# A change to a kernel

A Trainium2 kernel in Tile for eight cores. Each change is traced through the code before it is run; then its result is given, and at the end why.

## The inputs

From the reference program:

~~~python
kernel_name = 'mk_perceiver_d1_seqx_r4_47a45c'
~~~

The reference program's inputs, by name, type and shape, before any split over the cores:

~~~text
x: bfloat16 [16, 64, 256]
ctx_1024: bfloat16 [16, 256, 256]
L0_xattn_Wq: bfloat16 [256, 256]
L0_xattn_bq: bfloat16 [256]
L0_xattn_Wk: bfloat16 [256, 256]
L0_xattn_bk: bfloat16 [256]
L0_xattn_Wv: bfloat16 [256, 256]
L0_xattn_bv: bfloat16 [256]
L0_xattn_Wo: bfloat16 [256, 256]
L0_xattn_bo: bfloat16 [256]
L0_attn_W_qkv: bfloat16 [768, 256]
L0_attn_b_qkv: bfloat16 [768]
L0_attn_W_lat: bfloat16 [16, 16]
L0_attn_b_lat: bfloat16 [16]
L0_attn_W_proj: bfloat16 [256, 256]
L0_attn_b_proj: bfloat16 [256]
L0_ffn_router_w: bfloat16 [256, 8]
L0_ffn_router_b: bfloat16 [8]
L0_ffn_expert_up: bfloat16 [8, 1024, 256]
L0_ffn_expert_down: bfloat16 [8, 256, 1024]
~~~

## The kernel

This version passes the check below.

~~~python
import numpy as np
import ml_dtypes
import concourse.bass as bass
import concourse.tile as tile
from concourse import mybir
BF = mybir.dt.bfloat16
F32 = mybir.dt.float32
ACT = mybir.ActivationFunctionType
ALU = mybir.AluOpType
AX = mybir.AxisListType
NK = 256.0
EPS = 1e-5
NP = 3
MS, MA = 36.57, 0.4286
def input_shard_spec():
    ax = ("core_a", "core_b", "hbm")
    return {"x": (ax, None, None), "ctx_1024": (ax, None, None)}
def _window_counts():
    s, w = 64, 7
    half = w // 2
    cnt = np.zeros((s, s), np.float64)
    for i in range(s):
        a, b = max(0, i - half), min(s, i + half + 1)
        for k in range(a, b):
            cnt[i, k] += 1
        pad = w - (b - a)
        if pad > 0:
            cnt[i, s - 1 if a == 0 else 0] += pad
    return cnt
def _consts():
    bf = ml_dtypes.bfloat16
    p = np.arange(128)
    parts = {}
    parts["ident"] = np.eye(128)
    e = np.zeros((128, 2, 128))
    for c in range(2):
        e[p % 32 == c, c, :] = -1.0
    parts["E"] = e.reshape(128, 256)
    e2 = np.zeros((128, 2, 2, 64))
    for b in range(2):
        for c in range(2):
            e2[p % 32 == 16 * b + 2 * c, b, c, :] = -1.0
    parts["E2"] = e2.reshape(128, 256)
    q = np.arange(64)
    isel = np.zeros((2, 64, 2, 64))
    isel[:, q, :, q] = 1.0
    parts["isel"] = isel.reshape(128, 128)
    cnt = _window_counts()
    lm = np.where(cnt > 0, np.log(np.maximum(cnt, 1)), -30000.0)
    hi = lm.astype(bf).astype(np.float64)
    lo = np.where(cnt > 0, lm - hi, 0.0)
    parts["lm"] = np.tile(np.concatenate([hi, lo], 0), (1, 2))
    parts["bm"] = (p[:, None] // 16 == np.arange(8)[None, :]).astype(np.float64)
    off, cols, o = {}, [], 0
    for k, v in parts.items():
        off[k] = o
        o += v.shape[1]
        cols.append(v)
    off["ident"] = 0
    cb = np.concatenate(cols, 1).astype(np.float32).astype(bf)
    cf = np.zeros((128, 4), np.float32)
    cf[:, 0] = np.where((p // 16) % 2 == 0, 0.25, 0.0)
    cf[:, 1] = np.where((p // 16) % 2 == 1, 0.25, 0.0)
    return cb, off, cf
def kernel(tc, ins, outs):
    nc = tc.nc
    v, a, pe, gp = nc.vector, nc.scalar, nc.tensor, nc.gpsimd
    out = outs[0]
    cb_np, off, cf_np = _consts()
    cb_d = nc.inline_tensor(cb_np, name="cb_const")
    cf_d = nc.inline_tensor(cf_np, name="cf_const")
    with tc.sbuf_pool(name="w", bufs=1) as wp, tc.sbuf_pool(name="t", bufs=2) as tp, \
            tc.psum_pool(name="big", bufs=5) as bigp, tc.psum_pool(name="sm", bufs=2) as smp, \
            tc.psum_pool(name="res", bufs=1) as resp:
        def big(shape, dt=F32):
            return bigp.tile(shape, dt, tag="big", name="big")
        def sm(shape, dt=F32):
            return smp.tile(shape, dt, tag="sm", name="sm")
        x_sb = wp.tile([128, 256], BF, name="x_sb")
        nc.sync.dma_start(out=x_sb[:], in_=ins["x"].rearrange("b s d -> (b s) d"))
        ctxT = wp.tile([128, 2, 512], BF, name="ctxT")
        nc.sync.dma_start_transpose(out=ctxT[:], in_=ins["ctx_1024"].rearrange("b s d -> (b s) d"))
        def loadw(name, key, eng, n=2):
            t = wp.tile([128, n, 256], BF, name=name)
            src = ins[key] if key else ins["ctx_1024"].rearrange("b s d -> (b s) d")
            eng.dma_start(out=t[:], in_=src.rearrange("(c p) d -> p c d", p=128))
            return t
        cb = wp.tile([128, cb_np.shape[1]], BF, name="cb")
        cf = wp.tile([128, 4], F32, name="cf")
        bqr = wp.tile([1, 256], BF, name="bqr")
        nc.scalar.dma_start(out=cb[:, 0:128], in_=cb_d[:, 0:128])
        wq = loadw("wq", "L0_xattn_Wq", nc.scalar)
        wk = loadw("wk", "L0_xattn_Wk", nc.scalar)
        nc.sync.dma_start(out=cf[:], in_=cf_d[:, :])
        nc.sync.dma_start(out=bqr[:], in_=ins["L0_xattn_bq"][:].unsqueeze(0))
        ctxn = loadw("ctxn", None, nc.sync, 4)
        wv = loadw("wv", "L0_xattn_Wv", nc.sync)
        wqkv = loadw("wqkv", "L0_attn_W_qkv", nc.sync, 6)
        nc.sync.dma_start(out=cb[:, 128:], in_=cb_d[:, 128:])
        wo = wp.tile([128, 2, 256], BF, name="wo")
        for r in range(2):
            nc.sync.dma_start(out=wo[:, r, :], in_=ins["L0_xattn_Wo"].rearrange("(x r d) n -> r x d n", r=2, d=16)[r])
        ones = wp.tile([128, 256], BF, name="ones")
        v.memset(ones[:], 1.0)
        rows = wp.tile([128, 10, 256], BF, name="rows")
        v.memset(rows[:], 0.0)
        mhalf = wp.tile([128, 1], F32, name="mhalf")
        v.memset(mhalf[:], -0.5)
        ecst = wp.tile([128, 8], F32, name="ecst")
        v.memset(ecst[:], float(np.e))
        nkc = wp.tile([128, 1], BF, name="nkc")
        v.memset(nkc[:], -1.0 / NK)
        warm = wp.tile([128, 1], F32, name="warm")
        warm2 = wp.tile([128, 1], F32, name="warm2")
        gp.tensor_tensor(out=warm2[:], in0=ecst[:, 0:1], in1=mhalf[:], op=ALU.pow)
        def spin(ps, n):
            w = ps.shape[-1]
            for _ in range(n):
                pe.matmul(ps, lhsT=ones[:, 0:128], rhs=ones[:, 0:w], start=True, stop=True)
        wprojT = wp.tile([128, 2, 256], BF, name="wprojT")
        nc.sync.dma_start_transpose(out=wprojT[:], in_=ins["L0_attn_W_proj"][:, :])
        upT, dnT = [], []
        for e in range(8):
            u = wp.tile([128, 2, 1024], BF, name=f"up{e}")
            nc.sync.dma_start_transpose(out=u[:], in_=ins["L0_ffn_expert_up"][e])
            d = wp.tile([128, 8, 256], BF, name=f"dn{e}")
            nc.sync.dma_start_transpose(out=d[:], in_=ins["L0_ffn_expert_down"][e])
            upT.append(u)
            dnT.append(d)
        ident = cb[:, off["ident"]:off["ident"] + 128]
        E = cb[:, off["E"]:off["E"] + 256].rearrange("p (c k) -> p c k", c=2)
        E2 = cb[:, off["E2"]:off["E2"] + 256].rearrange("p (b c k) -> p b c k", b=2, c=2)
        isel = cb[:, off["isel"]:off["isel"] + 128]
        lm = cb[:, off["lm"]:off["lm"] + 128]
        bm = cb[:, off["bm"]:off["bm"] + 8]
        def layernorm(src, name):
            st = tp.tile([128, 6], F32, tag="st", name="st")
            v.bn_stats(out=st[:], in_=src)
            mv = tp.tile([128, 2], F32, tag="mv", name="mv")
            v.bn_aggr(out=mv[:], in_=st[:])
            ve = tp.tile([128, 1], F32, tag="ve", name="ve")
            v.tensor_scalar(out=ve[:], in0=mv[:, 1:2], scalar1=EPS, scalar2=None, op0=ALU.add)
            rs = tp.tile([128, 1], F32, tag="rs", name="rs")
            gp.tensor_tensor(out=rs[:], in0=ve[:], in1=mhalf[:], op=ALU.pow)
            xh = tp.tile([128, 256], BF, tag="xh", name="xh")
            v.tensor_scalar(out=xh[:], in0=src, scalar1=mv[:, 0:1], scalar2=rs[:], op0=ALU.subtract, op1=ALU.mult)
            ps = sm([128, 2, 128], BF)
            for c in range(2):
                pe.transpose(ps[:, c, :], xh[:, c * 128:(c + 1) * 128], ident)
            xT = wp.tile([128, 2, 128], BF, name=name)
            v.tensor_copy(out=xT[:], in_=ps[:])
            return xT
        order = tc.manual_schedule(engines={mybir.EngineType.PE, mybir.EngineType.Activation, mybir.EngineType.DVE, mybir.EngineType.Pool})
        order.__enter__()
        a.activation(warm[:], ones[:, 0:1], ACT.Relu)
        def wait_warm(n):
            idle = resp.tile([128, 512], F32, tag="res", name="res")
            spin(idle[:, 0:256], n)
        wait_warm(14)
        xT1 = layernorm(x_sb[:], "xT1")
        R = {k: i for i, k in enumerate(["bl", "bv", "bo", "aq", "ak", "av", "bp", "kl", "vl", "rb"])}
        gp.dma_start(out=rows[0:1, R["bv"], :], in_=ins["L0_xattn_bv"][:].unsqueeze(0))
        gp.dma_start(out=rows[0:1, R["aq"]:R["aq"] + 3, :], in_=ins["L0_attn_b_qkv"][:].rearrange("(a c d) -> a c d", a=1, c=3))
        gp.dma_start(out=rows[0:1, R["bl"], 0:128].rearrange("p (h d) -> p h d", d=16), in_=ins["L0_attn_b_lat"][:].unsqueeze(0).unsqueeze(0).to_broadcast([1, 8, 16]))
        wl = wp.tile([128, 16], BF, name="wl")
        gp.dma_start(out=wl[:], in_=ins["L0_attn_W_lat"][:, :].unsqueeze(0).to_broadcast([8, 16, 16]))
        for k, key in (("bo", "L0_xattn_bo"), ("bp", "L0_attn_b_proj")):
            gp.dma_start(out=rows[0:1, R[k], :], in_=ins[key][:].unsqueeze(0))
        gp.dma_start(out=rows[0:1, R["rb"], 0:8], in_=ins["L0_ffn_router_b"][:].unsqueeze(0))
        rw = wp.tile([128, 2, 8], BF, name="rw")
        gp.dma_start(out=rw[:], in_=ins["L0_ffn_router_w"].rearrange("(c p) e -> p c e", p=128))
        def row(k):
            return rows[:, R[k], :]
        def q_project(xT, wt, bias, name):
            ps = sm([128, 2, 128])
            for c in range(2):
                for kc in range(2):
                    pe.matmul(ps[:, c, :], lhsT=wt(kc, c), rhs=xT[:, kc, :], start=kc == 0, stop=False)
                pe.matmul(ps[:, c, :], lhsT=bias[:, c * 128:(c + 1) * 128], rhs=ones[0:bias.shape[0], 0:128], start=False, stop=True)
            q = wp.tile([128, 2, 2, 2, 64], BF, name=name)
            src = ps[:].rearrange("p c (b q) -> p c b q", b=2)
            v.tensor_scalar(out=q[:, :, :, 0, :], in0=src, scalar1=cf[:, 0:1], scalar2=None, op0=ALU.mult)
            a.activation(q[:, :, :, 1, :], src, ACT.Copy, scale=cf[:, 1:2])
            return q
        q1 = q_project(xT1, lambda kc, c: wq[:, kc, c * 128:(c + 1) * 128], bqr[:], "q1")
        kps = []
        for c in range(2):
            kps.append(big([128, 512]))
            for kc in range(2):
                pe.matmul(kps[c][:], lhsT=wk[:, kc, c * 128:(c + 1) * 128], rhs=ctxT[:, kc, :], start=kc == 0, stop=kc == 1)
        cs_ps = sm([128, 2, 2])
        for b in range(2):
            for c in range(2):
                for t in range(2):
                    pe.matmul(cs_ps[:, c, b:b + 1], lhsT=ctxn[:, b * 2 + t, c * 128:(c + 1) * 128], rhs=nkc[:], start=t == 0, stop=t == 1)
        csb = tp.tile([128, 2, 2], BF, name="csb")
        v.tensor_copy(out=csb[:], in_=cs_ps[:])
        wait_warm(1)
        mk_ps = sm([128, 2, 2])
        for c in range(2):
            for kc in range(2):
                pe.matmul(mk_ps[:, c, :], lhsT=wk[:, kc, c * 128:(c + 1) * 128], rhs=csb[:, kc, :], start=kc == 0, stop=kc == 1)
        mk = tp.tile([128, 2, 2], F32, name="mk")
        v.tensor_copy(out=mk[:], in_=mk_ps[:])
        kT = wp.tile([128, 2, 512], BF, name="kT")
        a.activation(kT[:, 0, 0:256], kps[0][:, 0:256], ACT.Identity, bias=mk[:, 0, 0:1])
        v.tensor_scalar(out=kT[:, 1, 0:256], in0=kps[1][:, 0:256], scalar1=mk[:, 1, 0:1], scalar2=None, op0=ALU.add)
        a.activation(kT[:, 0, 256:512], kps[0][:, 256:512], ACT.Identity, bias=mk[:, 0, 1:2])
        a.activation(kT[:, 1, 256:512], kps[1][:, 256:512], ACT.Identity, bias=mk[:, 1, 1:2])
        wait_warm(2)
        thl = [wp.tile([128, 4, 32], BF, name=f"thl{b}") for b in range(2)]
        low = [wp.tile([128, 4, 2], F32, name=f"low{b}") for b in range(2)]
        for b in range(2):
            gp.memset(thl[b][:], 0.0)
        def tau(b):
            return thl[b][:, :, 0:2]
        def small(tag):
            return tp.tile([128, 4, 2], F32, tag=tag, name=tag)
        mx = [wp.tile([128, 4, 2], F32, name=f"mx{b}") for b in range(2)]
        def plain_scores(b, g):
            ps = big([128, 2, 256])
            sl = slice(32 * g, 32 * g + 32)
            for c in range(2):
                pe.matmul(ps[:, c, :], lhsT=q1[sl, c, b, :, :], rhs=kT[sl, c, b * 256:(b + 1) * 256], start=True, stop=True,
                          tile_position=(32 * g, 0))
            return ps
        def row_max(b, g, ps):
            v.tensor_reduce(out=mx[b][:, g, :], in_=ps[:], axis=AX.X, op=ALU.max)
        def first_tau(b):
            dn, nu = small("dn"), small("nu")
            yield v.tensor_scalar(out=dn[:], in0=mx[b][:], scalar1=MS, scalar2=4.0, op0=ALU.mult, op1=ALU.add)
            v.scalar_tensor_tensor(out=nu[:], in0=mx[b][:], scalar=1.0 / MS, in1=mx[b][:], op0=ALU.subtract, op1=ALU.mult)
            yield v.reciprocal(out=dn[:], in_=dn[:])
            v.tensor_scalar(out=low[b][:], in0=mx[b][:], scalar1=-1.0, scalar2=-1.0 / NK, op0=ALU.add, op1=ALU.max)
            yield v.scalar_tensor_tensor(out=nu[:], in0=nu[:], scalar=MA * MS, in1=dn[:], op0=ALU.mult, op1=ALU.mult)
            yield v.tensor_tensor(out=tau(b), in0=nu[:], in1=low[b][:], op=ALU.max)
        tauT = [None, None]
        def tau_rows(b):
            ps = resp.tile([128, 128], BF, tag="res", name="res")
            pe.transpose(ps[:], thl[b][:].rearrange("p g r -> p (g r)"), ident)
            return ps
        def spread_rows(b, ps):
            tauT[b] = tp.tile([128, 128], BF, tag=f"tauT{b}", name="tauT")
            v.tensor_copy(out=tauT[b][:], in_=ps[:])
        def spread_tau(b):
            spread_rows(b, tau_rows(b))
        def scores(b):
            pss = [big([128, 2, 2, 128]) for g in range(4)]
            for c in range(2):
                for kc in range(2):
                    k0 = b * 256 + kc * 128
                    for g in range(4):
                        sl = slice(32 * g, 32 * g + 32)
                        pe.matmul(pss[g][:, c, kc, :], lhsT=kT[sl, c, k0:k0 + 128], rhs=q1[sl, c, b, :, :], start=True, stop=False, tile_position=(32 * g, 0))
                    for g in range(4):
                        sl = slice(32 * g, 32 * g + 32)
                        pe.matmul(pss[g][:, c, kc, :], lhsT=E[sl, c, :], rhs=tauT[b][sl, :], start=False, stop=True, tile_position=(32 * g, 0))
            return pss
        def kept(b, g, ps, on_dve=False):
            pt = tp.tile([128, 2, 2, 128], BF, tag=f"pt{b}{g}", name="pt")
            if on_dve:
                v.tensor_scalar(out=pt[:], in0=ps[:], scalar1=0.0, scalar2=None, op0=ALU.max)
            else:
                a.activation(pt[:], ps[:], ACT.Relu)
            return pt
        def support(b, g, pt):
            ct = tp.tile([128, 2, 2, 128], BF, tag=f"ct{b}{g}", name="ct")
            v.tensor_scalar(out=ct[:], in0=pt[:], scalar1=0.0, scalar2=None, op0=ALU.is_gt)
            return ct
        def sums(g, fs, pts):
            for i in range(2):
                for c in range(2):
                    for kc in range(2):
                        pe.matmul(fs[:, i, g, c:c + 1], lhsT=pts[i][:, c, kc, :], rhs=ones[:, 0:1], start=kc == 0, stop=kc == 1)
        def newton(b, fs, p):
            cn, w_, l_, lw = small("cn"), small("w_"), small("l_"), small("lw")
            yield v.reciprocal(out=cn[:], in_=fs[:, 1])
            yield v.scalar_tensor_tensor(out=w_[:], in0=fs[:, 0], scalar=1.0, in1=cn[:], op0=ALU.subtract, op1=ALU.mult)
            yield v.scalar_tensor_tensor(out=w_[:], in0=w_[:], scalar=1.4 if p == 0 else 1.0, in1=tau(b), op0=ALU.mult, op1=ALU.add)
            v.tensor_scalar(out=l_[:], in0=tau(b), scalar1=1.0 / NK, scalar2=None, op0=ALU.add)
            yield v.tensor_tensor(out=tau(b), in0=w_[:], in1=low[b][:], op=ALU.max)
            if p < NP - 2:
                v.scalar_tensor_tensor(out=lw[:], in0=fs[:, 0], scalar=1.0, in1=l_[:], op0=ALU.is_ge, op1=ALU.mult)
                yield v.scalar_tensor_tensor(out=low[b][:], in0=lw[:], scalar=-1.0 / NK, in1=low[b][:], op0=ALU.add, op1=ALU.max)
        v17 = wp.tile([128, 4, 16, 17], BF, name="v17")
        gp.memset(v17[:], 1.0)
        def values(b):
            ps = big([128, 2, 256])
            for t in range(2):
                for kc in range(2):
                    pe.matmul(ps[:, t, :], lhsT=ctxT[:, kc, (b * 2 + t) * 128:(b * 2 + t + 1) * 128], rhs=wv[:, kc, :], start=kc == 0, stop=False)
                pe.matmul(ps[:, t, :], lhsT=ones[:, 0:128], rhs=row("bv"), start=False, stop=True)
            for t in range(2):
                a.copy(out=v17[:, b * 2 + t, :, 0:16], in_=ps[:, t].rearrange("p (h d) -> p h d", d=16))
        wlx = tp.tile([128, 8, 16], BF, name="wlx")
        gp.tensor_tensor(out=wlx[:], in0=wl[:].unsqueeze(1).to_broadcast([128, 8, 16]), in1=bm.unsqueeze(2).to_broadcast([128, 8, 16]), op=ALU.mult)
        bd = wp.tile([128, 128], BF, name="bd")
        wT = wp.tile([128, 2, 768], BF, name="wT")
        def lat_blocks():
            bd_ps = sm([128, 128], BF)
            pe.transpose(bd_ps[:], wlx[:].rearrange("p h j -> p (h j)"), ident)
            a.copy(out=bd[:], in_=bd_ps[:])
        def fold(kc, j0, nj):
            ps = big([128, nj, 128])
            for j in range(nj):
                pe.matmul(ps[:, j, :], lhsT=wqkv[:, j0 + j, kc * 128:(kc + 1) * 128], rhs=ident if j0 + j < 2 else bd[:], start=True, stop=True)
            a.copy(out=wT[:, kc, j0 * 128:(j0 + nj) * 128], in_=ps[:].rearrange("p j d -> p (j d)"))
        def fold_bias():
            col_ps = sm([128, 4])
            for i in range(4):
                src = row("ak" if i < 2 else "av")
                pe.matmul(col_ps[:, i:i + 1], lhsT=src[:, (i % 2) * 128:(i % 2 + 1) * 128], rhs=ones[:, 0:1], start=True, stop=True)
            col = tp.tile([128, 4], BF, name="col")
            a.copy(out=col[:], in_=col_ps[:])
            brow_ps = sm([1, 4, 128])
            for i in range(4):
                pe.matmul(brow_ps[0:1, i, :], lhsT=col[:, i:i + 1], rhs=bd[:], start=True, stop=False)
                pe.matmul(brow_ps[0:1, i, :], lhsT=ones[:, 0:1], rhs=row("bl")[:, 0:128], start=False, stop=True)
            a.copy(out=rows[0:1, R["kl"]:R["kl"] + 2, :].rearrange("p a d -> p (a d)"), in_=brow_ps[:].rearrange("p i d -> p (i d)"))
        ps0 = [plain_scores(0, g) for g in range(3)]
        row_max(0, 0, ps0[0])
        values(0)
        row_max(0, 1, ps0[1])
        ps0.append(plain_scores(0, 3))
        row_max(0, 2, ps0[2])
        wait_warm(4)
        ps1 = [plain_scores(1, 0)]
        row_max(0, 3, ps0[3])
        values(1)
        wait_warm(3)
        t0 = first_tau(0)
        next(t0)
        row_max(1, 0, ps1[0])
        ps1 += [plain_scores(1, 1), plain_scores(1, 2), plain_scores(1, 3)]
        next(t0)
        lat_blocks()
        row_max(1, 1, ps1[1])
        next(t0)
        next(t0)
        fold(0, 0, 4)
        fold(1, 0, 4)
        wait_warm(4)
        row_max(1, 2, ps1[2])
        spread_tau(0)
        row_max(1, 3, ps1[3])
        t1 = first_tau(1)
        next(t1)
        wait_warm(2)
        pss = scores(0)
        for _ in t1:
            pass
        fold(0, 4, 2)
        fold(1, 4, 2)
        fold_bias()
        halves = [(p, b) for p in range(NP) for b in range(2)]
        pv = {}
        def values_of(b, g, pts):
            for i in range(2):
                for c in range(2):
                    for r in range(2):
                        for kc in range(2):
                            pe.matmul(pv[b][64 * r:64 * r + 64, i, c * 4 + g, :], lhsT=pts[i][:, c, kc, 64 * r:64 * r + 64],
                                      rhs=v17[:, b * 2 + kc, 8 * c + 2 * g + r, :], start=kc == 0, stop=kc == 1, tile_position=(0, 64 * r))
        oT = wp.tile([128, 2, 2, 64], BF, name="oT")
        def cross_out(b):
            o = pv[b]
            cn = tp.tile([128, 8], F32, tag="ocn", name="ocn")
            v.reciprocal(out=cn[:], in_=o[:, 1, :, 16])
            d_ = tp.tile([128, 8], F32, tag="od", name="od")
            v.scalar_tensor_tensor(out=d_[:], in0=o[:, 0, :, 16], scalar=1.0, in1=cn[:], op0=ALU.subtract, op1=ALU.mult)
            t_ = tp.tile([128, 8, 16], F32, tag="ot", name="ot")
            v.tensor_tensor(out=t_[:], in0=o[:, 1, :, 0:16], in1=d_[:].unsqueeze(2).to_broadcast([128, 8, 16]), op=ALU.mult)
            o1 = tp.tile([128, 128], BF, tag="o1", name="o1")
            v.tensor_tensor(out=o1[:].rearrange("p (x d) -> p x d", d=16), in0=o[:, 0, :, 0:16], in1=t_[:], op=ALU.subtract)
            ps = resp.tile([128, 128], BF, tag="res", name="res") if b == 0 else sm([128, 128], BF)
            pe.transpose(ps[:], o1[:], ident)
            a.copy(out=oT[:, :, b, :], in_=ps[:].rearrange("p (r q) -> p r q", r=2))
        def steps(gen, n=1):
            for _ in range(n):
                next(gen, None)
        res = None
        if True:
            upd = None
            for i, (p, b) in enumerate(halves):
                last = p == NP - 1
                nxt = halves[i + 1][1] if i + 1 < len(halves) else None
                if last:
                    full = sm([128, 512])
                    pv[b] = full[:, 0:272].rearrange("p (i x d) -> p i x d", i=2, x=8)
                else:
                    full = sm([128, 512])
                    fs = full[:, 0:16].rearrange("p (i g c) -> p i g c", i=2, g=4)
                if nxt is not None:
                    spin(full[:, 272:512], 9 if i < 2 else 6)
                add = (lambda g, pts: values_of(b, g, pts)) if last else (lambda g, pts: sums(g, fs, pts))
                pt, ct = [None] * 4, [None] * 4
                up = upd if upd is not None else iter(())
                pt[0] = kept(b, 0, pss[0])
                steps(up, 2)
                ct[0] = support(b, 0, pt[0])
                steps(up, 1)
                pt[1] = kept(b, 1, pss[1])
                ct[1] = support(b, 1, pt[1])
                steps(up, 1)
                add(0, (pt[0], ct[0]))
                pt[2] = kept(b, 2, pss[2])
                old = pss
                if nxt is not None and i > 0:
                    tauT_ps = tau_rows(nxt)
                add(1, (pt[1], ct[1]))
                ct[2] = support(b, 2, pt[2])
                if nxt is not None:
                    if i == 0:
                        tauT_ps = tau_rows(nxt)
                    spread_rows(nxt, tauT_ps)
                    pss = scores(nxt)
                add(2, (pt[2], ct[2]))
                pt[3] = kept(b, 3, old[3], on_dve=nxt is None)
                ct[3] = support(b, 3, pt[3])
                steps(up, 9)
                if nxt is None:
                    cross_out(0)
                    res = resp.tile([128, 256], F32, tag="res", name="res")
                    pe.matmul(res[:], lhsT=ident, rhs=x_sb[:], start=True, stop=False)
                    pe.matmul(res[:], lhsT=ones[:, 0:128], rhs=row("bo"), start=False, stop=False)
                add(3, (pt[3], ct[3]))
                upd = None if last else newton(b, fs, p)
            cross_out(1)
            for r in range(2):
                pe.matmul(res[:], lhsT=oT[:, r].rearrange("p b q -> p (b q)"), rhs=wo[:, r, :], start=False, stop=r == 1)
        order.__exit__(None, None, None)
        ml = wp.tile([128, 4, 32], BF, name="ml")
        gp.memset(ml[:], 0.0)
        nat = []
        for g in range(4):
            ps = big([128, 2, 2, 64])
            pe.matmul(ps[:].rearrange("p b c k -> p (b c) k"), lhsT=isel, rhs=lm[:, 0:64].unsqueeze(1).to_broadcast([128, 4, 64]), start=True, stop=True)
            nat.append(ps)
        xT2 = layernorm(res[:], "xT2")
        q2 = q_project(xT2, lambda kc, c: wT[:, kc, c * 128:(c + 1) * 128], row("aq"), "q2")
        kl_ps = sm([128, 2, 128])
        for c in range(2):
            for kc in range(2):
                pe.matmul(kl_ps[:, c, :], lhsT=wT[:, kc, 256 + c * 128:256 + (c + 1) * 128], rhs=xT2[:, kc, :], start=kc == 0, stop=False)
            pe.matmul(kl_ps[:, c, :], lhsT=row("kl")[:, c * 128:(c + 1) * 128], rhs=ones[:, 0:128], start=False, stop=True)
        klT = wp.tile([128, 2, 128], BF, name="klT")
        v.tensor_copy(out=klT[:], in_=kl_ps[:])
        vl_ps = sm([128, 256])
        for kc in range(2):
            pe.matmul(vl_ps[:], lhsT=xT2[:, kc, :], rhs=wT[:, kc, 512:768], start=kc == 0, stop=False)
        pe.matmul(vl_ps[:], lhsT=ones[:, 0:128], rhs=row("vl"), start=False, stop=True)
        vl = wp.tile([128, 16, 17], BF, name="vl")
        gp.memset(vl[:], 1.0)
        a.copy(out=vl[:, :, 0:16], in_=vl_ps[:].rearrange("p (h d) -> p h d", d=16))
        for g in range(4):
            sl = slice(32 * g, 32 * g + 32)
            ps = nat[g]
            for b in range(2):
                for c in range(2):
                    pe.matmul(ps[:, b, c, :], lhsT=q2[sl, c, b, :, :], rhs=klT[sl, c, b * 64:(b + 1) * 64], start=False, stop=True, tile_position=(32 * g, 0), skip_group_check=True)
            v.tensor_reduce(out=ml[:, g, :].rearrange("p (b r) -> p b r", b=2)[:, :, 0:4].rearrange("p b (c h) -> p b c h", h=2)[:, :, :, 0], in_=ps[:], axis=AX.X, op=ALU.max)
        ml_ps = sm([128, 128], BF)
        pe.transpose(ml_ps[:], ml[:].rearrange("p g r -> p (g r)"), ident)
        mT = tp.tile([128, 128], BF, name="mT")
        v.tensor_copy(out=mT[:], in_=ml_ps[:])
        P2 = wp.tile([128, 4, 2, 128], BF, name="P2")
        tra = []
        for g in range(4):
            ps = big([128, 2, 128])
            pe.matmul(ps[:], lhsT=lm, rhs=isel.unsqueeze(1).to_broadcast([128, 2, 128]), start=True, stop=True)
            tra.append(ps)
        for g in range(4):
            sl = slice(32 * g, 32 * g + 32)
            ps = tra[g]
            for b in range(2):
                pp = slice(64 * b, 64 * b + 64)
                tpos = (32 * g, 64 * b)
                for c in range(2):
                    pe.matmul(ps[pp, c, :], lhsT=klT[sl, c, b * 64:(b + 1) * 64], rhs=q2[sl, c, b, :, :], start=False, stop=False, tile_position=tpos, skip_group_check=True)
                    pe.matmul(ps[pp, c, :], lhsT=E2[sl, b, c, :], rhs=mT[sl, :], start=False, stop=True, tile_position=tpos, skip_group_check=True)
            a.activation(P2[:, g], ps[:], ACT.Exp)
        gl = tp.tile([128, 1], BF, name="gl")
        a.activation(gl[:], P2[:, 3, 1, 127:128], ACT.Gelu)
        o2_ps = sm([128, 16, 17])
        for b in range(2):
            pp = slice(64 * b, 64 * b + 64)
            for h in range(16):
                c, g, r = h // 8, (h % 8) // 2, h % 2
                pe.matmul(o2_ps[pp, h, :], lhsT=P2[pp, g, c, r * 64:(r + 1) * 64], rhs=vl[pp, h, :], start=True, stop=True, tile_position=(64 * b, 64 * b))
        rd = tp.tile([128, 16], F32, name="rd")
        v.reciprocal(out=rd[:], in_=o2_ps[:, :, 16])
        o2 = tp.tile([128, 16, 16], BF, name="o2")
        v.tensor_tensor(out=o2[:], in0=o2_ps[:, :, 0:16], in1=rd[:].unsqueeze(2).to_broadcast([128, 16, 16]), op=ALU.mult)
        o2T_ps = sm([128, 2, 128], BF)
        for c in range(2):
            pe.transpose(o2T_ps[:, c, :], o2[:].rearrange("p h d -> p (h d)")[:, c * 128:(c + 1) * 128], ident)
        o2T = wp.tile([128, 2, 128], BF, name="o2T")
        v.tensor_copy(out=o2T[:], in_=o2T_ps[:])
        pe.matmul(res[:], lhsT=ones[:, 0:128], rhs=row("bp"), start=False, stop=False, skip_group_check=True)
        for c in range(2):
            pe.matmul(res[:], lhsT=o2T[:, c, :], rhs=wprojT[:, c, :], start=False, stop=c == 1, skip_group_check=True)
        xT3 = layernorm(res[:], "xT3")
        acc = wp.tile([128, 256], F32, name="acc")
        a.copy(out=acc[:], in_=res[:])
        lg_ps = sm([128, 8])
        for c in range(2):
            pe.matmul(lg_ps[:], lhsT=xT3[:, c, :], rhs=rw[:, c, :], start=c == 0, stop=False)
        pe.matmul(lg_ps[:], lhsT=ones[:, 0:128], rhs=row("rb")[:, 0:8], start=False, stop=True)
        lg = tp.tile([128, 8], F32, name="lg")
        v.tensor_copy(out=lg[:], in_=lg_ps[:])
        m8 = tp.tile([128, 8], F32, name="m8")
        v.max(out=m8[:], in_=lg[:])
        df = tp.tile([128, 8], F32, name="df")
        v.tensor_scalar(out=df[:], in0=lg[:], scalar1=m8[:, 0:1], scalar2=None, op0=ALU.subtract)
        ex = tp.tile([128, 8], F32, name="ex")
        gp.tensor_tensor(out=ex[:], in0=ecst[:], in1=df[:], op=ALU.pow)
        se = tp.tile([128, 1], F32, name="se")
        v.tensor_reduce(out=se[:], in_=ex[:], axis=AX.X, op=ALU.add)
        v.reciprocal(out=se[:], in_=se[:])
        comb = wp.tile([128, 8], F32, name="comb")
        v.scalar_tensor_tensor(out=comb[:], in0=lg[:], scalar=m8[:, 1:2], in1=ex[:], op0=ALU.is_ge, op1=ALU.mult)
        v.tensor_scalar(out=comb[:], in0=comb[:], scalar1=se[:], scalar2=None, op0=ALU.mult)
        obf = wp.tile([128, 256], BF, name="obf")
        for e in range(8):
            hs = []
            for half in range(2):
                ps = big([128, 4, 128])
                for j in range(4):
                    f0 = (half * 4 + j) * 128
                    for c in range(2):
                        pe.matmul(ps[:, j, :], lhsT=upT[e][:, c, f0:f0 + 128], rhs=xT3[:, c, :], start=c == 0, stop=c == 1)
                h = tp.tile([128, 4, 128], BF, tag=f"h{half}", name="h")
                a.activation(h[:], ps[:], ACT.Gelu)
                hs.append(h)
            y = sm([128, 256])
            for j in range(8):
                pe.matmul(y[:], lhsT=hs[j // 4][:, j % 4, :], rhs=dnT[e][:, j, :], start=j == 0, stop=j == 7)
            v.scalar_tensor_tensor(out=obf[:] if e == 7 else acc[:], in0=y[:], scalar=comb[:, e:e + 1], in1=acc[:], op0=ALU.mult, op1=ALU.add)
        every = wp.tile([128, 8, 256], BF, name="every")
        with tc.collective(replica_groups=[list(range(8))], shared_outs=[every[:]], sems=1) as cc:
            (recv,) = cc.sems
            cc.remote_dma_broadcast_einops(every[:], obf[:], remote_sem=recv, repeat="R p f -> S p R f")
            cc.wait_inc(recv, 16, acquire=[every[:]])
        nc.sync.dma_start(out=out.rearrange("(r b) s d -> (b s) r d", r=8), in_=every[:])
~~~

## The check

Each version is built for the chip and then run in the instruction-level simulator with its race detector on. The run must end, and the outputs must be finite and agree with the reference within bounds. A version can fail by a data race, a semaphore race, a deadlock, NaN or inf, wrong values, a read of memory that it has not written, or a refusal by the build. The simulator fills memory that was never written with NaN and refuses most reads of bytes that still belong to an earlier tile. Tile gives a tile its slot at its first write; tiles of one tag take their slots in the order in which the code first writes them, while other ready work may be reordered; a deadlock over slots is found when the kernel is built.

## Change 1, to the kernel above

~~~diff
--- before.py
+++ after.py
@@ -93,7 +93,6 @@
         wk = loadw("wk", "L0_xattn_Wk", nc.scalar)
         nc.sync.dma_start(out=cf[:], in_=cf_d[:, :])
         nc.sync.dma_start(out=bqr[:], in_=ins["L0_xattn_bq"][:].unsqueeze(0))
-        ctxn = loadw("ctxn", None, nc.sync, 4)
         wv = loadw("wv", "L0_xattn_Wv", nc.sync)
         wqkv = loadw("wqkv", "L0_attn_W_qkv", nc.sync, 6)
         nc.sync.dma_start(out=cb[:, 128:], in_=cb_d[:, 128:])
@@ -108,8 +107,6 @@
         v.memset(mhalf[:], -0.5)
         ecst = wp.tile([128, 8], F32, name="ecst")
         v.memset(ecst[:], float(np.e))
-        nkc = wp.tile([128, 1], BF, name="nkc")
-        v.memset(nkc[:], -1.0 / NK)
         warm = wp.tile([128, 1], F32, name="warm")
         warm2 = wp.tile([128, 1], F32, name="warm2")
         gp.tensor_tensor(out=warm2[:], in0=ecst[:, 0:1], in1=mhalf[:], op=ALU.pow)
@@ -182,20 +179,21 @@
             v.tensor_scalar(out=q[:, :, :, 0, :], in0=src, scalar1=cf[:, 0:1], scalar2=None, op0=ALU.mult)
             a.activation(q[:, :, :, 1, :], src, ACT.Copy, scale=cf[:, 1:2])
             return q
-        q1 = q_project(xT1, lambda kc, c: wq[:, kc, c * 128:(c + 1) * 128], bqr[:], "q1")
         kps = []
-        for c in range(2):
+        def key_scores(c):
             kps.append(big([128, 512]))
             for kc in range(2):
                 pe.matmul(kps[c][:], lhsT=wk[:, kc, c * 128:(c + 1) * 128], rhs=ctxT[:, kc, :], start=kc == 0, stop=kc == 1)
-        cs_ps = sm([128, 2, 2])
-        for b in range(2):
-            for c in range(2):
-                for t in range(2):
-                    pe.matmul(cs_ps[:, c, b:b + 1], lhsT=ctxn[:, b * 2 + t, c * 128:(c + 1) * 128], rhs=nkc[:], start=t == 0, stop=t == 1)
+        cs = tp.tile([128, 2, 2], F32, name="cs")
+        junk = tp.tile([128, 256], BF, name="junk")
+        for c in range(2):
+            for b in range(2):
+                a.activation(junk[:], ctxT[:, c, b * 256:(b + 1) * 256], ACT.Copy, scale=-1.0 / NK, accum_out=cs[:, c, b:b + 1])
+        key_scores(0)
+        q1 = q_project(xT1, lambda kc, c: wq[:, kc, c * 128:(c + 1) * 128], bqr[:], "q1")
+        key_scores(1)
         csb = tp.tile([128, 2, 2], BF, name="csb")
-        v.tensor_copy(out=csb[:], in_=cs_ps[:])
-        wait_warm(1)
+        v.tensor_copy(out=csb[:], in_=cs[:])
         mk_ps = sm([128, 2, 2])
         for c in range(2):
             for kc in range(2):
@@ -207,7 +205,6 @@
         v.tensor_scalar(out=kT[:, 1, 0:256], in0=kps[1][:, 0:256], scalar1=mk[:, 1, 0:1], scalar2=None, op0=ALU.add)
         a.activation(kT[:, 0, 256:512], kps[0][:, 256:512], ACT.Identity, bias=mk[:, 0, 1:2])
         a.activation(kT[:, 1, 256:512], kps[1][:, 256:512], ACT.Identity, bias=mk[:, 1, 1:2])
-        wait_warm(2)
         thl = [wp.tile([128, 4, 32], BF, name=f"thl{b}") for b in range(2)]
         low = [wp.tile([128, 4, 2], F32, name=f"low{b}") for b in range(2)]
         for b in range(2):
@@ -217,13 +214,14 @@
         def small(tag):
             return tp.tile([128, 4, 2], F32, tag=tag, name=tag)
         mx = [wp.tile([128, 4, 2], F32, name=f"mx{b}") for b in range(2)]
-        def plain_scores(b, g):
-            ps = big([128, 2, 256])
-            sl = slice(32 * g, 32 * g + 32)
+        def plain_scores(b, gs):
+            pss = [big([128, 2, 256]) for g in gs]
             for c in range(2):
-                pe.matmul(ps[:, c, :], lhsT=q1[sl, c, b, :, :], rhs=kT[sl, c, b * 256:(b + 1) * 256], start=True, stop=True,
-                          tile_position=(32 * g, 0))
-            return ps
+                for g, ps in zip(gs, pss):
+                    sl = slice(32 * g, 32 * g + 32)
+                    pe.matmul(ps[:, c, :], lhsT=q1[sl, c, b, :, :], rhs=kT[sl, c, b * 256:(b + 1) * 256], start=True, stop=True,
+                              tile_position=(32 * g, 0))
+            return pss
         def row_max(b, g, ps):
             v.tensor_reduce(out=mx[b][:, g, :], in_=ps[:], axis=AX.X, op=ALU.max)
         def first_tau(b):
@@ -274,10 +272,11 @@
                         pe.matmul(fs[:, i, g, c:c + 1], lhsT=pts[i][:, c, kc, :], rhs=ones[:, 0:1], start=kc == 0, stop=kc == 1)
         def newton(b, fs, p):
             cn, w_, l_, lw = small("cn"), small("w_"), small("l_"), small("lw")
+            if p < NP - 2:
+                v.tensor_scalar(out=l_[:], in0=tau(b), scalar1=1.0 / NK, scalar2=None, op0=ALU.add)
             yield v.reciprocal(out=cn[:], in_=fs[:, 1])
             yield v.scalar_tensor_tensor(out=w_[:], in0=fs[:, 0], scalar=1.0, in1=cn[:], op0=ALU.subtract, op1=ALU.mult)
             yield v.scalar_tensor_tensor(out=w_[:], in0=w_[:], scalar=1.4 if p == 0 else 1.0, in1=tau(b), op0=ALU.mult, op1=ALU.add)
-            v.tensor_scalar(out=l_[:], in0=tau(b), scalar1=1.0 / NK, scalar2=None, op0=ALU.add)
             yield v.tensor_tensor(out=tau(b), in0=w_[:], in1=low[b][:], op=ALU.max)
             if p < NP - 2:
                 v.scalar_tensor_tensor(out=lw[:], in0=fs[:, 0], scalar=1.0, in1=l_[:], op0=ALU.is_ge, op1=ALU.mult)
@@ -317,41 +316,35 @@
                 pe.matmul(brow_ps[0:1, i, :], lhsT=col[:, i:i + 1], rhs=bd[:], start=True, stop=False)
                 pe.matmul(brow_ps[0:1, i, :], lhsT=ones[:, 0:1], rhs=row("bl")[:, 0:128], start=False, stop=True)
             a.copy(out=rows[0:1, R["kl"]:R["kl"] + 2, :].rearrange("p a d -> p (a d)"), in_=brow_ps[:].rearrange("p i d -> p (i d)"))
-        ps0 = [plain_scores(0, g) for g in range(3)]
-        row_max(0, 0, ps0[0])
+        ps0 = plain_scores(0, range(4))
+        ps1 = plain_scores(1, (0,))
+        for g in range(4):
+            row_max(0, g, ps0[g])
+        ps1 += plain_scores(1, (1,))
         values(0)
-        row_max(0, 1, ps0[1])
-        ps0.append(plain_scores(0, 3))
-        row_max(0, 2, ps0[2])
-        wait_warm(4)
-        ps1 = [plain_scores(1, 0)]
-        row_max(0, 3, ps0[3])
-        values(1)
-        wait_warm(3)
+        ps1 += plain_scores(1, (2,))
         t0 = first_tau(0)
         next(t0)
         row_max(1, 0, ps1[0])
-        ps1 += [plain_scores(1, 1), plain_scores(1, 2), plain_scores(1, 3)]
+        ps1 += plain_scores(1, (3,))
         next(t0)
         lat_blocks()
         row_max(1, 1, ps1[1])
         next(t0)
         next(t0)
+        values(1)
+        wait_warm(4)
         fold(0, 0, 4)
-        fold(1, 0, 4)
-        wait_warm(4)
+        wait_warm(2)
         row_max(1, 2, ps1[2])
         spread_tau(0)
         row_max(1, 3, ps1[3])
         t1 = first_tau(1)
         next(t1)
-        wait_warm(2)
         pss = scores(0)
         for _ in t1:
             pass
-        fold(0, 4, 2)
-        fold(1, 4, 2)
-        fold_bias()
+        fold(1, 0, 4)
         halves = [(p, b) for p in range(NP) for b in range(2)]
         pv = {}
         def values_of(b, g, pts):
@@ -390,6 +383,8 @@
                 else:
                     full = sm([128, 512])
                     fs = full[:, 0:16].rearrange("p (i g c) -> p i g c", i=2, g=4)
+                if i == 0:
+                    fold_bias()
                 if nxt is not None:
                     spin(full[:, 272:512], 9 if i < 2 else 6)
                 add = (lambda g, pts: values_of(b, g, pts)) if last else (lambda g, pts: sums(g, fs, pts))
@@ -398,10 +393,9 @@
                 pt[0] = kept(b, 0, pss[0])
                 steps(up, 2)
                 ct[0] = support(b, 0, pt[0])
-                steps(up, 1)
+                steps(up, 2)
                 pt[1] = kept(b, 1, pss[1])
                 ct[1] = support(b, 1, pt[1])
-                steps(up, 1)
                 add(0, (pt[0], ct[0]))
                 pt[2] = kept(b, 2, pss[2])
                 old = pss
@@ -415,6 +409,8 @@
                     spread_rows(nxt, tauT_ps)
                     pss = scores(nxt)
                 add(2, (pt[2], ct[2]))
+                if i in (0, 1):
+                    fold(i, 4, 2)
                 pt[3] = kept(b, 3, old[3], on_dve=nxt is None)
                 ct[3] = support(b, 3, pt[3])
                 steps(up, 9)
~~~

### Trace

1. The hunks in diff order.
 - `ctxn` load and `nkc` are dropped.
 - `key_scores(c)` is split around `q_project`. Column sums move from PE (`cs_ps`, tag `sm`) to ScalarE with `accum_out=cs[:, c, b:b + 1]` and a `junk` output.
 - `wait_warm(1)` and `wait_warm(2)` (tag `res`) are dropped.
 - `plain_scores(b, gs)` makes several `big` tiles and runs c outside g.
 - `newton` computes `l_` earlier and only when `p < NP - 2`.
 - The prologue is reordered: the `big` sequence, `values`, `fold` and `wait_warm` all move.
 - `fold(0, 4, 2)`, `fold(1, 4, 2)` and `fold_bias()` move into the loop over `halves`. `steps(up, 1)` twice becomes one `steps(up, 2)`.

2. Removed names: is `ctxn`, `nkc` or `cs_ps` still read? Their only readers were the deleted matmuls, and `csb` now copies `cs[:]`. `loadw` keeps its `key` branch unused. Nothing dangles.

3. Column sums. Each of four activations reads `ctxT[:, c, b*256:(b+1)*256]`, scales by -1/256 and accumulates 256 columns into `cs[:, c, b]`. ScalarE's accumulator sums fp32 results along the free dim, as the Trainium skill (ScalarE activation tables) states. `ctxT` chunk c holds feature c*128+p, the same index as the old `lhsT=ctxn[:, ..., c*128:...]` result. Shape [128,2,2] indexed (chunk, batch) matches `csb[:, kc, :]`. The four activations write all of `cs` before the DVE copy, and Tile orders that pair. `junk` is rewritten on one engine and never read. Values hold.

4. `newton`. `l_` needs the old tau: the generator body starts at the first `next`, before the tau write at the fourth yield, so `l_` is old tau + 1/256 as before. For p = 1 and 2 `l_` has no reader. With `steps(up, 2)` twice, the fourth yield, which writes `tau`, still precedes `tau_rows(nxt)`. For p = 0 the `low` update comes at `steps(up, 9)`, before that half's next use. Closed.

5. `sm` tag, 2 slots, in loop trip i=0. `full = sm(...)` is called before `fold_bias()`, but its first write is `spin(full[:, 272:512], 9)` after it. First-write order is `col_ps`, `brow_ps`, `full`. `col_ps` is released by `a.copy(out=col[:], ...)`, which stands ahead of `kept(0,0)` on ScalarE and waits only on earlier PE work. `full` takes that slot, and the i=1 tile takes `brow_ps`'s. No cycle there.

6. `big` tag, 5 slots, prologue by hand. `kps[0]`, `kps[1]`, then `ps0[0..2]` fill five. `ps0[3]` and `ps1[0]` need the `kps` slots, released by the `kT` writes (ScalarE and DVE), which precede in code and depend on `mk` alone. `ps1[1]` follows `row_max(0,0)`, `values(0)` follows `row_max(0,1)`, `ps1[2]` follows `row_max(0,2)`, `ps1[3]` follows `row_max(0,3)`. All four reductions are ahead on DVE.
 `values(1)` needs one of `ps1[0]` (reduced already) or `values(0)` (copied by ScalarE). `fold(0, 0, 4)` is likewise served. `scores(0)` needs four slots, from `ps1[0..3]`, `values(1)` and the fold, all of whose readers precede it. `fold(1, 0, 4)` takes the fifth beside four live `pss`, and its copy precedes the loop. The prologue is sound.

7. `big` tag in loop trip i=0 (p=0, b=0, nxt=1). At entry `pss[0..3]` hold four slots, and the fifth is free once the fold copy has run.
 - `kept(b, 0, pss[0])`, `kept(b, 1, pss[1])`, `kept(b, 2, pss[2])` run on ScalarE and release three. Free: 4.
 - `pss = scores(nxt)` first-writes four tiles. Free: 0. Live: `old[3]` plus four new ones.
 - `if i in (0, 1): fold(i, 4, 2)` follows. Its `ps = big([128, nj, 128])` is a sixth tile at its first matmul.

8. Which reader can free a slot for that matmul? The new four are read by `kept` in trip i=1, later. `old[3]` is read by `pt[3] = kept(b, 3, old[3], on_dve=nxt is None)`. Here nxt is 1, so `on_dve` is False and the read is `a.activation(pt[:], ps[:], ACT.Relu)` on ScalarE. It is printed after the fold.

9. Can that ScalarE read go ahead of the fold? `fold` ends with `a.copy(out=wT[:, kc, 512:768], in_=ps...)`, also on ScalarE and before `kept(b, 3, ...)` in code. The region is inside `tc.manual_schedule(engines={PE, Activation, DVE, Pool})`, closed only after the loop, so ScalarE keeps code order as its name and engine set say. ScalarE's queue is also strict FIFO, as the Trainium skill (PSUM) states. The chain is then:
 - the fold matmul waits for `old[3]`'s slot;
 - that slot waits for `kept(b, 3, old[3])` on ScalarE;
 - `kept` stands behind `a.copy` of the fold;
 - `a.copy` waits for the fold matmul.
 This closes on itself.

10. Might a different count leave a slot? `tc.psum_pool(name="big", bufs=5)` is unchanged, with `sm` 2 and `res` 1 filling the 8 banks. In the earlier kernel both `fold(.., 4, 2)` calls stood before the loop, with four `pss` live and the fifth slot passing from fold to fold, so the loop itself never exceeded five. Here it needs six. Trip i=1 repeats the pattern with `fold(1, 4, 2)`; trips 2 to 5 have no fold.

11. Remaining places. `bd` is written by `lat_blocks` before `fold(0,4,2)` and `fold_bias`. `rows` "kl" and "vl" and all of `wT` are written before `q2` and `kl_ps`. The row tiles of one `plain_scores` call write different `big` tiles that are live together, hence separate banks. `res` tiles remain sequential with one slot.

12. Weighing: numerics, `sm` and `res` slots all close. The one fault is the sixth `big` tile at `fold(i, 4, 2)`, placed before the ScalarE read that would free `old[3]`. It does not depend on timing if ScalarE keeps its written order; only a scheduler free to lift `kept` over the copy would escape. The forecast is a slot deadlock found when the kernel is built.

Verdict before the run: it deadlocks (chance of passing: 6 in 100).

### Result

The version deadlocked.

~~~text
concourse.bass_interp.DeadlockException: Deadlock detected!
Tile big_502 (needed by I-503, InstMatmult from kernel.py::305) is waiting for a slot of tag 'big' (without tag= or offset=, a tile's tag is its name) of pool 'big' (bufs=5); all of that tag's slots are held by big_354, big_458, big_459, big_460, big_461.
If the tiles on a line above must be live at the same time, raise bufs= for their tag or give some of them another tag.
Core 0, ins I-504, InstMatmult from kernel.py::305 deadlocked waiting for instruction I-503, InstMatmult from kernel.py::305 to start in instruction I-504
Core 0, ins I-505, InstTensorCopy from kernel.py::306 deadlocked waiting for instruction I-503, InstMatmult from kernel.py::305 to complete in instruction I-505
Core 0, ins I-505, InstTensorCopy from kernel.py::306 deadlocked waiting for instruction I-504, InstMatmult from kernel.py::305 to complete in instruction I-505
Core 0, ins I-507, InstActivation from kernel.py::262 deadlocked waiting for instruction I-505, InstTensorCopy from kernel.py::306 to start in instruction I-507
Core 0, ins I-509, InstTensorScalarPtr from kernel.py::266 deadlocked waiting for instruction I-507, InstActivation from kernel.py::262 to complete in instruction I-509
Core 0, ins I-510, InstMatmult from kernel.py::272 deadlocked waiting for instruction I-507, InstActivation from kernel.py::262 to complete in instruction I-510
Core 0, ins I-510, InstMatmult from kernel.py::272 deadlocked waiting for instruction I-504, InstMatmult from kernel.py::305 to start in instruction I-510
Core 0, ins I-511, InstMatmult from kernel.py::272 deadlocked waiting for instruction I-507, InstActivation from kernel.py::262 to complete in instruction I-511
Core 0, ins I-511, InstMatmult from kernel.py::272 deadlocked waiting for instruction I-510, InstMatmult from kernel.py::272 to start in instruction I-511
Core 0, ins I-512, InstMatmult from kernel.py::272 deadlocked waiting for instruction I-507, InstActivation fro
~~~

## Trying a fix

Steps 7 to 9 found this. The refused tile `big_502` is the `ps` of `fold(i, 4, 2)`; the five holders fit `old[3]` and the four tiles of `scores(nxt)`. I-503 and I-504 are line 305's matmuls, I-505 line 306's copy, I-507 the `kept` of line 262. The printed message is cut at I-512. `kept` must precede `fold`.

~~~diff
--- before.py
+++ after.py
@@ -410,7 +410,7 @@
                     pss = scores(nxt)
                 add(2, (pt[2], ct[2]))
+                pt[3] = kept(b, 3, old[3], on_dve=nxt is None)
                 if i in (0, 1):
                     fold(i, 4, 2)
-                pt[3] = kept(b, 3, old[3], on_dve=nxt is None)
                 ct[3] = support(b, 3, pt[3])
                 steps(up, 9)
~~~

`kept(b, 3, old[3])` now stands ahead of the fold's copy on ScalarE and needs only scores already written, so the fold takes the slot of `old[3]`. In the next trip the copy and three `kept` reads free four slots for `scores(nxt)`, so five suffice in both trips. No new tile is added. The remaining risk is a fault elsewhere in the change that the build deadlock hid, perhaps in `accum_out` or the reordered prologue; the trace's account of both holds up. Chance of passing: 90 in 100.

The patched version passed the check.

The pass confirms that no slot cycle remains and that the rest of change 1 holds in the simulator; the patched version was not run on a chip. The patch cures the fault for the check and keeps every hunk. It gives up only the written place of the fold ahead of that trip's fourth `kept`, an order that five slots could not serve. The printed code shows no second place to mend. No hunk was tested alone.

## Why change 1 failed

The rule that decides the case is that `manual_schedule` keeps the written order of the engines in its set: the message shows an activation waiting for the fold's copy to start. When every slot is held and the read that must free one runs on the same engine as the new tile's own evacuation, that read must therefore be written ahead of the evacuation. Before the change both late folds stood ahead of the loop and used the one slot that four live score tiles left free.

On a chip. The build stops while the instructions are being ordered, so no program exists and nothing reaches a chip.

The trace in hindsight. The forecast of a deadlock was right, by the right cause. Steps 7 to 9 decided it.

Step 2 is false in "`loadw` keeps its `key` branch unused": the remaining calls use `ins[key]`, and the unused branch is the `else` with `ctx_1024`. Its "only readers were the deleted matmuls" also misses that `cs_ps` was read by the old `csb` copy, which the diff replaces. Step 6 says the `kT` writes "depend on `mk` alone", but each also reads its `kps` tile, whose matmuls stand earlier. None of these has a bearing on the result.

Step 9 rested partly on the name `manual_schedule`; the message settles that doubt, and with it the escape in step 12. That trip i=1 would also stop, as step 10 says, was not run separately. The patched version passed with everything else of the change in place, which supports the steps that closed the numerics and the `sm` and `res` slots.

To carry over. When work that takes a slot of a shared tag is moved within code whose engines keep the written order, count the live tiles at its first write, and check that the reader which frees a slot is not queued behind that work's own evacuation on the same engine.
